# A change to a kernel

A Trainium2 kernel in raw Bass. Each change is traced through the code before it is run; then its result is given, and at the end why.

## The inputs

From the reference program:

~~~python
kernel_name = 'mk_macaron_d1_jaxref_r8_7475c8'
~~~

The reference program's inputs, by name, type and shape:

~~~text
L0_attn_x: float32 [2, 512, 256]
L0_attn_Wq: float32 [256, 128]
L0_attn_Wk: float32 [256, 128]
L0_attn_Wkg1: float32 [256, 16]
L0_attn_Wkg2: float32 [16, 128]
L0_attn_bkg2: float32 [128]
L0_attn_Wv: float32 [256, 256]
L0_attn_Wg: float32 [256, 256]
L0_attn_bg: float32 [256]
L0_attn_Wo: float32 [256, 256]
L0_attn_ln1_w: float32 [256]
L0_attn_ln2_w: float32 [256]
L0_attn_W1: float32 [256, 704]
L0_attn_W3: float32 [256, 704]
L0_attn_W2: float32 [704, 256]
L0_ffn_weight: float32 [256, 256]
L0_ffn_bias: float32 [256]
~~~

## The kernel

This version passes the check below. Parts that the changes do not touch are left out, as marked.

~~~python
from collections import Counter
from contextlib import ExitStack
import numpy as np
import concourse.bass as bass
from concourse import mybir
F32 = mybir.dt.float32
BF16 = mybir.dt.bfloat16
F16 = mybir.dt.float16
ALU = mybir.AluOpType
ACT = mybir.ActivationFunctionType
AX = mybir.AxisListType
P = 128
B, L, D = 2, 512, 256
KC = D // P
H = 16
KD = D // 2 // H
HD = D // H
RANK = 16
HID = 704
FULL = HID // P
LAST = HID - FULL * P
OCT = P // H
QMAX = 127.0
OFFSET = 1536.0
ROUND = 12582912.0 + 0x6600
EPS = 1e-5
NORMALIZER = 16.0
KSCALE = float(D // H) ** -0.5
TABLES = {"exp": "natural_log_exp_and_others", "silu": "silu_and_others"}
TILES = B * L // P
UNITS = [(0, 0, 1), (0, 1, 1), (0, 2, 2), (1, 0, 2), (1, 2, 1), (1, 3, 1)]
NU = len(UNITS)
WIDEST = P * max(count for _, _, count in UNITS)
def whole(block):
    return block.bitcast(F16).rearrange("p (n two) -> p n two", two=2)[:, :, 0]
def batch(u):
    return UNITS[u][0]
def count(u):
    return UNITS[u][2]
def width(u):
    return P * UNITS[u][2]
def first_tile(u):
    b, first, _ = UNITS[u]
    return b * (L // P) + first
def tiles_of(u):
    return first_tile(u), first_tile(u) + count(u)
def tiles(u):
    return slice(*tiles_of(u))
def tokens(u):
    return slice(P * first_tile(u), P * first_tile(u) + width(u))
def own(u):
    _, first, _ = UNITS[u]
    return slice(P * first, P * first + width(u))
ORDER = (0, 2, 4, 6, 1, 3, 5, 7)
GROUP = 4
NG = HD // GROUP
JOINED = [512 // width(u) for u in range(NU)]
SCANS = [HD // n for n in JOINED]
CONTINUED = [u for u in range(NU) if UNITS[u][1]]
SHARED = {5: 0}
BIG = 4000.0
PAIRS = 3
def stages(text):
    return [tuple(int(w) if w.isdigit() else w for w in stage.split()) for stage in text.split(",")]
STAGES = {
    "sync": stages(
        "x 0, x 1, x 2, wload kg, x 3, wload wv, x 4, wload wkq, x 5, wload wgo, wload w13, wload w2, load 0 0, "
        "load 0 2, load 0 4, load 0 6, load 0 1, load 0 3, load 0 5, load 0 7, load 1 0, load 1 2, load 1 4, load "
        "1 6, load 1 1, load 1 3, load 1 5, load 1 7, load 2 0, load 2 2, load 2 4, load 2 6, load 2 1, load 2 3, "
# ... lines 70 to 72 left out
    "gpsimd": stages(
        "bias, xb 0, xb 1, xb 2, xb 3, xs 1 0, nbz, wvc, xs 1 1, xs 1 2, nm 0, xb 4, xs 1 3, xs 1 4, nm 1, decay "
        "0, xb 5, kv 0 0, kv 0 2, kv 0 4, kv 0 6, xs 1 5, kv 0 1, nrs 3, kv 0 3, kv 0 5, nm 2, nm 3, decay 1, kv "
        "0 7, nrs 4, kv 1 0, kv 1 2, kv 1 4, kv 1 6, kv 1 1, kv 1 3, kv 1 5, kv 1 7, nm 4, decay 2, kv 2 0, kv 2 "
        "2, kv 2 4, kv 2 6, mrs 0, nrs 5, kv 2 1, kv 2 3, nm 5, skip 0, kv 2 5, kv 2 7, kv 3 0, kv 3 2, decay 3, "
        "kv 3 4, mrs 1, kv 3 6, kv 3 1, kv 3 3, kv 3 5, kv 3 7, kv 4 0, mrs 2, kv 4 2, kv 4 4, kv 4 6, kv 4 1, kv "
        "4 3, kv 4 5, kv 4 7, decay 4, kv 5 0, kv 5 2, kv 5 4, skip 1, skip 2, kv 5 6, kv 5 1, decay 5, kv 5 3, "
        "kv 5 5, kv 5 7, x2b 0, mrs 3, mrs 4, x2b 1, x2b 2, skip 3, mrs 5, skip 4, skip 5, xs 2 0, xs 2 1, xs 2 "
        "2, x2b 3, x2b 4, xs 2 3, x2b 5, xs 2 4, xs 2 5"),
    "vector": stages(
        "consts, stats 1 0, stats 1 1, wmax, wround, wqT, amax 1 0, amax 1 1, stats 1 2, stats 1 3, vsum, ffn 1 "
        "0, stats 1 4, moments 0, amax 1 2, norm1 0, amax 1 3, ffn 1 1, stats 1 5, moments 1, ffn 1 2, amax 1 4, "
        "norm1 1, moments 2, ffn 1 3, norm1 2, amax 1 5, ffn 1 4, moments 3, scan 0 0, moments 4, scan 0 1, qs 0 "
        "0, qs 0 1, scan 0 2, scan 0 3, qs 0 2, qs 0 3, ffn 1 5, carry 1 0, og 0, scan 1 0, scan 1 1, on 0, qs 1 "
        "0, qs 1 1, carry 1 1, res 0, scan 1 2, scan 1 3, qs 1 2, qs 1 3, moments 5, carry 2 0, og 1, scan 2 0, "
        "scan 2 1, on 1, scan 2 2, scan 2 3, res 1, qs 2 0, qs 2 1, carry 2 1, hid 0 0, scan 2 4, hid 0 1, scan 2 "
        "5, hid 0 2, scan 2 6, scan 2 7, qs 2 2, qs 2 3, x2 0, scan 3 0, scan 3 1, stats 2 0, og 2, on 2, qs 3 0, "
        "hid 1 0, scan 3 2, res 2, scan 3 3, hid 1 1, scan 3 4, scan 3 5, scan 3 6, qs 3 1, hid 1 2, scan 3 7, qs "
        "3 2, qs 3 3, carry 4 0, scan 4 0, x2 1, hid 2 0, carry 4 1, scan 4 1, og 3, qs 4 0, scan 4 2, hid 2 1, "
        "on 3, hid 2 2, scan 4 3, res 3, carry 5 0, carry 5 1, qs 4 1, qs 4 2, qs 4 3, stats 2 1, scan 5 0, scan "
        "5 1, og 4, x2 2, amax 2 0, on 4, stats 2 2, qs 5 0, qs 5 1, scan 5 2, res 4, hid 3 0, scan 5 3, hid 3 1, "
        "qs 5 2, qs 5 3, hid 3 2, amax 2 1, amax 2 2, og 5, on 5, x2 3, res 5, hid 4 0, hid 4 1, hid 4 2, stats 2 "
        "3, x2 4, hid 5 0, hid 5 1, stats 2 4, ffn 2 0, hid 5 2, amax 2 3, amax 2 4, ffn 2 1, x2 5, stats 2 5, "
        "ffn 2 2, amax 2 5, ffn 2 3, ffn 2 4, ffn 2 5"),
    "scalar": stages(
        "cen 1 0, cen 1 1, wround, wdiag, round 1 0, round 1 1, wqT, hws, xqT 1 0, xqT 1 1, cen 1 2, cen 1 3, cen "
        "1 4, gw, nrs 0, round 1 2, xnT 1 0, xqT 1 2, v 0, round 1 3, nrs 1, z 0, xqT 1 3, round 1 4, k 0, xnT 1 "
        "1, cen 1 5, xqT 1 4, nrs 2, k 1, z 1, v 1, a 0, xnT 1 2, table silu, g 0, g 1, g 2, round 1 5, xin 0, "
        "norm1 3, v 2, xqT 1 5, xnT 1 3, table exp, a 1, osq 0, z 2, xin 1, rstd 0, k 2, norm1 4, xin 2, xnT 1 4, "
        "k 3, z 3, sq 0, v 3, a 2, v 4, osq 1, k 4, norm2 0, z 4, rstd 1, table silu, g 3, norm1 5, xnT 2 0, g 4, "
        "silu 0 0, xnT 1 5, sq 1, xin 3, silu 0 1, silu 0 2, xin 4, table exp, a 3, v 5, k 5, norm2 1, z 5, osq "
        "2, xnT 2 1, rstd 2, table silu, silu 1 0, silu 1 1, sq 2, norm2 2, g 5, xnT 2 2, silu 1 2, silu 2 0, "
        "table exp, a 4, osq 3, table silu, silu 2 1, table exp, rstd 3, table silu, silu 2 2, table exp, a 5, "
        "cen 2 0, sq 3, norm2 3, osq 4, xin 5, xnT 2 3, cen 2 1, rstd 4, table silu, silu 3 0, sq 4, cen 2 2, "
        "norm2 4, silu 3 1, silu 3 2, osq 5, xnT 2 4, round 2 0, round 2 1, table exp, rstd 5, sq 5, table silu, "
        "silu 4 0, round 2 2, norm2 5, silu 4 1, silu 4 2, xnT 2 5, cen 2 3, xqT 2 0, xqT 2 1, silu 5 0, silu 5 "
        "1, silu 5 2, cen 2 4, round 2 3, xqT 2 2, round 2 4, cen 2 5, xqT 2 3, xqT 2 4, round 2 5, xqT 2 5"),
    "tensor": stages(
        "warm0 14, wquant, wscale, xqT 1 0, xqT 1 1, ffn 1 0, warm 5, gatew, warm 5, xnT 1 0, ffn 1 1, xqT 1 2, v "
        "0, ffn 1 2, kz 0, xqT 1 3, warm 8, xnT 1 1, ffn 1 3, q 0, xqT 1 4, kz 1, q 1, ffn 1 4, v 1, xnT 1 2, g "
        "0, g 1, g 2, v 2, xqT 1 5, xnT 1 3, kz 2, ffn 1 5, sum 0 0, sum 0 1, q 2, var 0, kz 3, wo 0, xnT 1 4, v "
        "3, sum 1 0, v 4, kz 4, sum 1 1, g 3, var 1, q 3, xnT 2 0, wo 1, g 4, xnT 1 5, up 0 0, up 0 1, up 0 2, v "
        "5, kz 5, down 0 0, down 0 1, down 0 2, sum 2 0, sum 2 1, q 4, xnT 2 1, var 2, up 1 0, wo 2, up 1 1, g 5, "
        "down 1 0, down 1 1, xnT 2 2, up 1 2, up 2 0, down 1 2, sum 3 0, sum 3 1, up 2 1, var 3, up 2 2, wo 3, q "
        "5, down 2 0, down 2 1, sum 4 0, sum 4 1, xnT 2 3, down 2 2, var 4, up 3 0, wo 4, up 3 1, up 3 2, sum 5 "
        "0, sum 5 1, xnT 2 4, down 3 0, var 5, down 3 1, down 3 2, wo 5, up 4 0, up 4 1, up 4 2, xnT 2 5, down 4 "
        "0, down 4 1, xqT 2 0, xqT 2 1, down 4 2, up 5 0, up 5 1, ffn 2 0, up 5 2, down 5 0, xqT 2 2, ffn 2 1, "
        "down 5 1, down 5 2, ffn 2 2, xqT 2 3, xqT 2 4, ffn 2 3, ffn 2 4, xqT 2 5, ffn 2 5"),
}
ROTATING = (4, 5, 6, 7)
DECAY_BANK, Q_BANK, O_BANK = 0, 1, 3
def keys_of(s):
    if s[0] in ("sum", "q", "warm", "warm0"):
        return []
    if s[0] == "wquant":
        return [("wqT", k) for k in range(KC)]
    if s[0] == "wscale":
        return [("ws",)]
    if s[0] == "up":
        return [("upa", *s[1:]), ("upb", *s[1:])]
    if s[0] == "down":
        return [("x2", s[1])]
    return [s]
def bank_plan():
# ... lines 137 to 140 left out
    for at, s in enumerate(STAGES["tensor"]):
        def idle():
            return min((number for number in ROTATING if number not in held), key=used.get)
        if s[0] == "warm":
            plan[("warm", at)] = (idle(), 0, last.get(idle()))
        for key in keys_of(s):
            n += 1
            if key not in plan:
# ... lines 149 to 151 left out
                last[number] = key
                held.add(number)
            left[key] -= 1
            used[plan[key][0]] = n
# ... lines 156 to 158 left out
PLAN = bank_plan()
def macaron_block(nc, x, w_ffn, small, gate, w_v, w_kq, w_go, w_up, w_down, out):
    ctx = ExitStack()
    with ctx:
        def sb(name, shape, dt=F32):
            return ctx.enter_context(nc.sbuf_tensor(name, shape, dt))
        def sem(name):
            return ctx.enter_context(nc.semaphore(name))
# ... lines 167 to 170 left out
        xqT = sb("xqT", [P, KC, B * L], BF16)
# ... lines 172 to 179 left out
        first = sb("first", [P, 2])
        kv = sb("kv", [P, sum(HD * width(u) for u in range(NU) if u not in SHARED)])
        qs = sb("qs", [P, 2, OCT * WIDEST])
        osq = sb("osq", [P, 2, 2 * WIDEST])
        og = sb("og", [P, 2, 2 * WIDEST])
        sil = sb("sil", [P, 2, 2 * WIDEST])
        hid = sb("hid", [P, 2, FULL * WIDEST])
        hid_last = sb("hid_last", [P, 2, WIDEST])
        wv = sb("wv", [P, KC, D])
# ... lines 189 to 210 left out
        half_exp = sb("half_exp", [P, 2, 2])
        stats = sb("stats", [P, TILES, 6])
        mv = sb("mv", [P, 3, TILES, 2])
        var = sb("var", [P, 2, TILES])
        amax = sb("amax", [P, 2, TILES])
        xs = sb("xs", [P, 2, TILES])
        inv = sb("inv", [P, 2, TILES])
        nvar = sb("nvar", [P, 2, TILES])
        nrs = sb("nrs", [P, 2, TILES])
        nm = sb("nm", [P, 2, TILES])
        ssum = sb("ssum", [P, TILES])
        mrs = sb("mrs", [P, TILES])
        bank = [ctx.enter_context(nc.psum_tensor(f"bank{i}", [P, 512], F32)) for i in range(8)]
        filled = {i: sem(f"filled{i}") for i in ROTATING}
        x_loaded = [sem(f"x_loaded{u}") for u in range(NU)]
        w_loaded = sem("w_loaded")
        small_loaded = sem("small_loaded")
        loaded = {n: sem(f"{n}_loaded") for n in ("kg", "wv", "wkq", "wgo", "wup", "w2")}
        const_step = sem("const_step")
        zeros_ready = sem("zeros_ready")
        ident16_ready = sem("ident16_ready")
        pads_ready = sem("pads_ready")
        vector_step = sem("vector_step")
        scalar_step = sem("scalar_step")
        pool_step = sem("pool_step")
        matrices_ready = sem("matrices_ready")
        wscale_ready = sem("wscale_ready")
        wq_ready = [sem(f"wq{j}_ready") for j in range(2)]
        wqT_ready = [sem(f"wqT{k}_ready") for k in range(KC)]
        diag_ready = sem("diag_ready")
# ... lines 241 to 244 left out
        nbz_ready = sem("nbz_ready")
        moments_ready = [None, sem("moments1_ready"), sem("moments2_ready")]
        centered = [None, sem("centered1"), sem("centered2")]
        amax_ready = [None, sem("amax1_ready"), sem("amax2_ready")]
        inv_ready = [None, sem("inv1_ready"), sem("inv2_ready")]
        xq_ready = [None, sem("xq1_ready"), sem("xq2_ready")]
        xqT_ready = [None, sem("xqT1_ready"), sem("xqT2_ready")]
        xs_ready = [None, sem("xs1_ready"), sem("xs2_ready")]
        ffn_done = [None, sem("ffn1_done"), sem("ffn2_done")]
        xb_ready = sem("xb_ready")
        nvar_ready = sem("nvar_ready")
        nrs_ready = [sem(f"nrs_ready{u}") for u in range(NU)]
        nm_ready = sem("nm_ready")
        xn_ready = [None] + [[sem(f"xn{st}_ready{u}") for u in range(NU)] for st in (1, 2)]
        xT_ready = [None, sem("xT1_ready"), sem("xT2_ready")]
        v_ready = sem("v_ready")
        v_spread = [[sem(f"v_spread{i}_{c}") for c in range(OCT)] for i in range(2)]
        k_ready = sem("k_ready")
        q_ready = sem("q_ready")
        lg_step = sem("lg_step")
        ln_ready = sem("ln_ready")
# ... lines 266 to 272 left out
        scanned = sem("scanned")
        carried = sem("carried")
        qs_ready = sem("qs_ready")
# ... lines 276 to 290 left out
        def emptied_by(key):
# ... lines 292 to 308 left out
            if kind == "g":
                return g_ready, u + 1
            if kind == "var":
                return on_ready, u + 1
            if kind == "wo":
                return res_ready, u + 1
            if kind in ("upa", "upb"):
                return hid_ready, PAIRS * key[1] + key[2] + 1
            if kind == "x2":
                return x2_ready, u + 1
        def to_fill(key):
            number, _, former = PLAN[key]
            if former:
                nc.tensor.wait_ge(*emptied_by(former))
                if former[0] == "kz":
                    nc.tensor.wait_ge(rl_ready, former[1] + 1)
            return bank[number], filled[number]
        def complete(eng, key):
            number, fills, _ = PLAN[key]
            eng.wait_ge(filled[number], fills)
            return bank[number]
        def rows_of(a, u):
            b, first, count = UNITS[u]
            return a[b, first * P:(first + count) * P, :].rearrange("(i p) c -> p i c", p=P)
        def all_of(a, u):
            return a[:, tiles(u), :].rearrange("p i c -> p (i c)")
        def gated(u):
            return gs[:, 2 * tokens(u).start:2 * tokens(u).stop]
        def segments(u):
            base = sum(HD * width(v) for v in range(SHARED.get(u, u)))
            return kv[:, base:base + HD * width(u)].rearrange("p (s n) -> p s n", n=width(u))
        def values(u):
            return v_sb[:, 2 * tokens(u).start:2 * tokens(u).stop]
        def nth_pair(u, c):
            return OCT * u + ORDER.index(c) + 1
        def pair(c):
            at = 2 * ORDER.index(c)
            return slice(at, at + 2)
        def quads(g):
            return slice(GROUP * g, GROUP * g + GROUP)
        def products(u, par):
            return qs[:, par, 0:OCT * width(u)].rearrange("p (s n) -> p s n", n=width(u))
        def scans_before(u):
            return sum(SCANS[:u])
        def halves_before(u):
            return 2 * sum(v < u for v in CONTINUED)
        w_gate, w_out = wgo[:, 0:2, :], wgo[:, 2:4, :]
        wk, wq = wkq[:, 0, :, :], wkq[:, 1, :, :]
        w1, w3, wl = wup[:, :, 0:FULL * P], wup[:, :, FULL * P:2 * FULL * P], wup[:, :, 2 * FULL * P:2 * HID]
        bz, lnw = smalls[:, 0:1], smalls[:, 1:5].rearrange("p (i k) -> p i k", i=2)
        bgc, half_bias = smalls[:, 5:7], smalls[:, 7:7 + D]
        block = ctx.enter_context(nc.Block())
        @block.sync
        def _(sync):
            for s in STAGES["sync"]:
                if s[0] == "x":
                    u = s[1]
                    sync.dma_start(x_in[:, tiles(u), :], rows_of(x, u)).then_inc(x_loaded[u], 16)
                elif s[0] == "wload":
# ... lines 368 to 380 left out
                elif s[0] == "load":
                    _, u, c = s
                    sync.wait_ge(v_ready, u + 1)
                    if u in SHARED and c == ORDER[0]:
                        former = SHARED[u]
                        sync.wait_ge(qs_ready, NG * (former + 1))
                        sync.wait_ge(carried, halves_before(former + 2))
                    if u >= 2:
                        sync.wait_ge(kv_ready, nth_pair(u - 2, c))
                    n = 2 * width(u)
                    src = values(u)[c::OCT, :]
                    dst = segments(u)[:, pair(c), :].rearrange("p t n -> p (t n)")
                    sync.dma_start(dst, src.unsqueeze(1).broadcast_to([H, KD, n])).then_inc(v_spread[u % 2][c], 16)
                elif s[0] == "store":
                    u = s[1]
                    sync.wait_ge(ffn_done[2], u + 1)
                    sync.dma_start(rows_of(out, u), x_in[:, tiles(u), :]).then_inc(stored, 16)
            sync.wait_ge(stored, 16 * NU)
        @block.gpsimd
        def _(pool):
# ... lines 401 to 417 left out
            def step():
                nonlocal steps
                steps += 1
                return steps
            for s in STAGES["gpsimd"]:
# ... lines 423 to 426 left out
                elif s[0] == "nbz":
                    pool.wait_ge(small_loaded, 16)
                    pool.tensor_scalar(nbz[:, :], bz[:, :], -1.0, 0.0, ALU.mult, ALU.add).then_inc(nbz_ready, 1)
                elif s[0] == "wvc":
                    pool.wait_ge(vsum_ready, 1)
# ... lines 432 to 473 left out
                elif s[0] == "kv":
                    _, u, c = s
                    T = width(u)
# ... lines 477 to 481 left out
                elif s[0] == "decay":
                    u = s[1]
                    T = width(u)
# ... lines 485 to 511 left out
        def _(act):
# ... lines 513 to 517 left out
            def step():
                nonlocal steps
                steps += 1
                return steps
            for s in STAGES["scalar"]:
# ... lines 523 to 558 left out
                elif s[0] == "xqT":
                    _, st, u = s
                    T = width(u)
# ... lines 562 to 577 left out
                elif s[0] == "xnT":
                    _, st, u = s
                    T = width(u)
# ... lines 581 to 587 left out
                elif s[0] == "z":
                    u = s[1]
                    T = width(u)
                    pb = complete(act, ("kz", u))
                    z = pb[:, T:2 * T]
                    if u == 0:
# ... lines 594 to 601 left out
                    act.activation(lg[:, u % 2, 0:T], lg[:, u % 2, 0:T], ACT.Ln, bias=1.0).then_inc(ln_ready, 1)
                elif s[0] == "a":
                    u = s[1]
                    T = width(u)
                    act.wait_ge(gl_ready, u + 1)
                    if u in CONTINUED:
                        if u - 2 in CONTINUED:
                            act.wait_ge(carried, halves_before(u - 1))
                        act.activation(first[:, u % 2:u % 2 + 1], gl_first[:, u % 2:u % 2 + 1], ACT.Exp,
                                       scale=-1.0 / NORMALIZER).then_inc(first_ready, 1)
                    if u:
                        act.wait_ge(scanned, scans_before(u))
                    decays = bank[DECAY_BANK][:, :].rearrange("p (s n) -> p s n", n=T)
                    act.activation(decays, gl[:, u % 2, 0:T].unsqueeze(1).broadcast_to([P, JOINED[u], T]), ACT.Exp,
                                   scale=-1.0 / NORMALIZER).then_inc(a_ready, 1)
                elif s[0] == "v":
                    u = s[1]
                    T = width(u)
                    pb = complete(act, s)
                    act.activation(values(u), pb[:, 0:2 * T], ACT.Copy).then_inc(v_ready, 1)
                elif s[0] == "k":
                    u = s[1]
                    T = width(u)
                    pb = complete(act, ("kz", u))
                    act.activation(k_sb[:, tokens(u)], pb[:, 0:T], ACT.Copy, scale=KSCALE).then_inc(k_ready, 1)
                elif s[0] == "xin":
# ... lines 628 to 633 left out
                elif s[0] == "g":
                    u = s[1]
                    T = width(u)
# ... lines 637 to 641 left out
                elif s[0] == "osq":
                    u = s[1]
                    T = width(u)
                    act.wait_ge(summed, 2 * (u + 1))
                    if u >= 2:
                        complete(act, ("var", u - 2))
                    act.activation(osq[:, u % 2, 0:2 * T], bank[O_BANK][:, 0:2 * T], ACT.Square).then_inc(osq_ready, 1)
                elif s[0] == "rstd":
                    u = s[1]
                    T = width(u)
                    pb = complete(act, ("var", u))
                    act.activation(pb[:, 0:T], pb[:, 0:T], ACT.Ln, bias=epsc[:, :]).then_inc(lnvar_ready, 1)
                    act.wait_ge(lnvar_ready, u + 1)
# ... lines 655 to 674 left out
                elif s[0] == "silu":
                    _, u, n = s
                    T = width(u)
# ... lines 678 to 688 left out
        def _(pe):
            def project(dst, weights, u):
                for k in range(KC):
                    mm = pe.matmul(dst, weights[k], xT[:, k, tokens(u)], start=(k == 0), stop=(k == KC - 1))
                return mm
            for at, s in enumerate(STAGES["tensor"]):
# ... lines 695 to 726 left out
                elif s[0] in ("xqT", "xnT"):
                    kind, st, u = s
                    T = width(u)
# ... lines 730 to 734 left out
                    for k in range(KC):
                        for i in range(count(u)):
                            to = pb[:, k * T + i * P:k * T + i * P + P]
                            block = cen[:, first_tile(u) + i, k * P:k * P + P]
                            if kind == "xqT":
                                mm = pe.matmul(to, whole(block), ident16[:, :], start=True, stop=True)
                            else:
                                mm = pe.transpose(to, block, ident[:, :])
                    mm.then_inc(full, 1)
                elif s[0] == "ffn":
                    _, st, u = s
                    if st == 1 and u == 0:
# ... lines 747 to 750 left out
                    for i in range(count(u)):
                        rows = slice(tokens(u).start + i * P, tokens(u).start + i * P + P)
                        for k in range(KC):
                            mm = pe.matmul(pb[:, i * D:i * D + D], xqT[:, k, rows], wqT[:, k, :],
                                           start=(k == 0), stop=(k == KC - 1))
                    mm.then_inc(full, 1)
                elif s[0] == "kz":
                    u = s[1]
                    T = width(u)
# ... lines 760 to 762 left out
                    pb, full = to_fill(s)
                    project(pb[:, T:2 * T], [gw[:, k, :] for k in range(KC)], u)
                    project(pb[:, 0:T], [wk[:, k, :] for k in range(KC)], u).then_inc(full, 1)
                elif s[0] == "v":
                    u = s[1]
                    T = width(u)
                    pe.wait_ge(wv_ready, 2)
                    pe.wait_ge(xT_ready[1], u + 1)
                    pb, full = to_fill(s)
                    for t in range(2):
                        mm = project(pb[:, t * T:t * T + T], [wv[:, k, t * P:t * P + P] for k in range(KC)], u)
                    mm.then_inc(full, 1)
                elif s[0] == "q":
                    u = s[1]
                    T = width(u)
                    pe.wait_ge(xT_ready[1], u + 1)
                    pe.wait_ge(loaded["wkq"], 16)
                    if u >= 2:
                        pe.wait_ge(qs_ready, NG * (u - 1))
                    project(bank[Q_BANK + u % 2][:, 0:T], [wq[:, k, :] for k in range(KC)], u).then_inc(q_ready, 1)
                elif s[0] == "g":
                    u = s[1]
                    T = width(u)
                    pe.wait_ge(loaded["wgo"], 16)
                    pe.wait_ge(xT_ready[1], u + 1)
                    pb, full = to_fill(s)
                    for t in range(2):
                        mm = project(pb[:, t * T:t * T + T], [w_gate[:, k, t * P:t * P + P] for k in range(KC)], u)
                    mm.then_inc(full, 1)
                elif s[0] == "sum":
                    _, u, par = s
                    T = width(u)
                    if u == 0 and par == 0:
                        pe.wait_ge(matrices_ready, 3)
                    if u and par == 0:
                        pe.wait_ge(og_ready, u)
                    pe.wait_ge(qs_ready, NG * u + 2 * (par + 1))
                    for i in range(GROUP):
                        mm = pe.matmul(bank[O_BANK][32 * i:32 * i + 32, 0:2 * T], pick[:, par, :],
                                       products(u, par)[:, 2 * i:2 * i + 2, :].rearrange("p t n -> p (t n)"),
                                       start=(par == 0), stop=(par == 1), tile_position=(0, 32 * i))
                    mm.then_inc(summed, 1)
                elif s[0] == "var":
                    u = s[1]
                    T = width(u)
# ... lines 808 to 813 left out
                elif s[0] == "wo":
                    u = s[1]
                    T = width(u)
# ... lines 817 to 819 left out
                    for i in range(count(u)):
                        for t in range(2):
                            mm = pe.matmul(pb[:, i * D:i * D + D], og[:, u % 2, t * T + i * P:t * T + i * P + P],
                                           w_out[:, t, :], start=(t == 0), stop=(t == 1))
                    mm.then_inc(full, 1)
                elif s[0] == "up":
                    _, u, n = s
                    T = width(u)
# ... lines 828 to 838 left out
                elif s[0] == "down":
                    _, u, n = s
                    T = width(u)
# ... lines 842 to 860 left out
        def _(dve):
            steps = 0
            def step():
                nonlocal steps
                steps += 1
                return steps
            def moments(src, which, u, done):
                for i in range(*tiles_of(u)):
                    ins = dve.bn_stats(stats[:, i, :], src[:, i, :])
                ins.then_inc(vector_step, 1)
                dve.wait_ge(vector_step, step())
                for i in range(*tiles_of(u)):
                    ins = dve.bn_aggr(mv[:, which, i, :], stats[:, i, :])
                ins.then_inc(done, 1)
            for s in STAGES["vector"]:
                if s[0] == "consts":
# ... lines 877 to 881 left out
                    dve.tensor_scalar(headmean[:, H:P].rearrange("p (m h) -> p m h", h=H),
                                      headmean[:, 0:H].unsqueeze(1).broadcast_to([P, OCT - 1, H]), 1.0 / HD, None,
                                      ALU.mult).then_inc(vector_step, 1)
                    dve.wait_ge(vector_step, step())
                    dve.tensor_copy(headmean[:, 0:H], headmean[:, H:2 * H]).then_inc(matrices_ready, 1)
# ... lines 887 to 903 left out
                elif s[0] == "wqT":
                    pb = complete(dve, ("wqT", 1))
                    dve.tensor_scalar(wqT[:, 1, :], pb[:, 0:D], -OFFSET, None, ALU.add).then_inc(wqT_ready[1], 1)
                elif s[0] == "vsum":
                    dve.wait_ge(loaded["wv"], 16)
# ... lines 909 to 912 left out
                    dve.wait_ge(vector_step, step())
                    dve.tensor_scalar(vsum[:, :], vsum[:, :], -1.0 / HD, None, ALU.mult).then_inc(vsum_ready, 1)
                elif s[0] == "stats":
                    _, st, u = s
# ... lines 917 to 929 left out
                elif s[0] == "xqT":
                    _, st, u = s
                    T = width(u)
                    pb = complete(dve, s)
                    dve.tensor_scalar(xqT[:, :, tokens(u)], pb[:, 0:KC * T].rearrange("p (k n) -> p k n", k=KC),
                                      -OFFSET, None, ALU.add).then_inc(xqT_ready[st], 1)
                elif s[0] == "xnT":
                    _, st, u = s
                    T = width(u)
# ... lines 939 to 945 left out
                elif s[0] == "v":
                    u = s[1]
                    T = width(u)
                    pb = complete(dve, s)
                    dve.tensor_copy(values(u), pb[:, 0:2 * T]).then_inc(v_ready, 1)
                elif s[0] == "amax":
# ... lines 952 to 955 left out
                    dve.wait_ge(amax_ready[st], u + 1)
                    dve.reciprocal(inv[:, st - 1, tiles(u)], amax[:, st - 1, tiles(u)]).then_inc(vector_step, 1)
                    dve.wait_ge(vector_step, step())
                    dve.tensor_scalar(inv[:, st - 1, tiles(u)], inv[:, st - 1, tiles(u)], -QMAX, -EPS ** -0.5 * 1e12,
                                      ALU.mult, ALU.max).then_inc(inv_ready[st], 1)
                elif s[0] == "round":
                    _, st, u = s
# ... lines 963 to 967 left out
                elif s[0] == "ffn":
# ... lines 969 to 973 left out
                    for i in range(count(u)):
                        tile = first_tile(u) + i
                        ins = dve.scalar_tensor_tensor(out=pb[:, i * D:i * D + D], in0=pb[:, i * D:i * D + D],
                                                       scalar=xs[:, st - 1, tile:tile + 1], in1=half_ws[:, :],
                                                       op0=ALU.mult, op1=ALU.mult)
                    ins.then_inc(vector_step, 1)
                    dve.wait_ge(vector_step, step())
                    if st == 1:
                        dve.wait_ge(xb_ready, u + 1)
                        base, dst = x1, x1
                    else:
                        dve.wait_ge(x2b_ready, u + 1)
                        base, dst = xin, x_in
                    dve.tensor_tensor(all_of(dst, u), all_of(base, u), pb[:, 0:count(u) * D], ALU.add
                                      ).then_inc(ffn_done[st], 1)
                elif s[0] == "moments":
                    u = s[1]
                    dve.wait_ge(ffn_done[1], u + 1)
                    moments(x1, 1, u, vector_step)
                    dve.wait_ge(vector_step, step())
                    dve.tensor_scalar(nvar[:, 0, tiles(u)], mv[:, 1, tiles(u), 1], EPS, None, ALU.add)
                    dve.tensor_scalar(nvar[:, 1, tiles(u)], mv[:, 1, tiles(u), 1], 1.0 + EPS, EPS * EPS,
                                      ALU.mult, ALU.add).then_inc(nvar_ready, 1)
                elif s[0] == "norm1":
                    u = s[1]
                    dve.wait_ge(nrs_ready[u], 1)
                    for i in range(*tiles_of(u)):
                        ins = dve.tensor_scalar(cen[:, i, :], x1[:, i, :], mv[:, 1, i, 0:1],
                                                nrs[:, 1, i:i + 1], ALU.subtract, ALU.mult)
                    ins.then_inc(xn_ready[1][u], 1)
                elif s[0] == "carry":
                    _, u, half = s
                    cols = slice(half * HD // 2, (half + 1) * HD // 2)
                    dve.wait_ge(first_ready, CONTINUED.index(u) + 1)
                    dve.wait_ge(kv_ready, OCT * u + OCT // 2 * (half + 1))
                    dve.wait_ge(scanned, scans_before(u - 1) + SCANS[u - 1] // 2 * (half + 1))
                    dve.scalar_tensor_tensor(out=segments(u)[:, cols, 0], in0=segments(u - 1)[:, cols, width(u - 1) - 1],
                                             scalar=first[:, u % 2:u % 2 + 1], in1=segments(u)[:, cols, 0],
                                             op0=ALU.mult, op1=ALU.add).then_inc(carried, 1)
                elif s[0] == "scan":
                    _, u, g = s
                    n = JOINED[u]
                    dve.wait_ge(a_ready, u + 1)
                    if u in CONTINUED:
                        dve.wait_ge(carried, halves_before(u) + 2 * g // SCANS[u] + 1)
                    else:
                        dve.wait_ge(kv_ready, OCT * u + n // 2 * (g + 1))
                    slot = segments(u)[:, n * g:n * g + n, :].rearrange("p s n -> p (s n)")
                    dve.tensor_tensor_scan(slot, bank[DECAY_BANK][:, :], slot, 0.0, ALU.mult, ALU.add
                                           ).then_inc(scanned, 1)
                elif s[0] == "qs":
                    _, u, g = s
                    T = width(u)
                    par, half = divmod(g, 2)
                    dve.wait_ge(q_ready, u + 1)
                    dve.wait_ge(scanned, scans_before(u) + SCANS[u] // NG * (g + 1))
                    if u:
                        dve.wait_ge(summed, 2 * u - 1 + par)
                    query = bank[Q_BANK + u % 2][:, 0:T].unsqueeze(1).broadcast_to([P, GROUP, T])
                    dve.tensor_tensor(products(u, par)[:, quads(half), :], segments(u)[:, quads(g), :], query,
                                      ALU.mult).then_inc(qs_ready, 1)
                elif s[0] == "og":
                    u = s[1]
                    T = width(u)
                    if u >= 2:
                        complete(dve, ("wo", u - 2))
                    dve.wait_ge(osq_ready, u + 1)
                    dve.wait_ge(g_ready, u + 1)
                    dve.tensor_tensor(og[:, u % 2, 0:2 * T], gated(u), bank[O_BANK][:, 0:2 * T], ALU.mult
                                      ).then_inc(og_ready, 1)
                elif s[0] == "on":
                    u = s[1]
                    T = width(u)
                    dve.wait_ge(rstd_ready, u + 1)
                    dve.wait_ge(og_ready, u + 1)
                    number, _, _ = PLAN[("var", u)]
                    rstd = bank[number][:, 0:T].unsqueeze(1).broadcast_to([P, 2, T])
                    rows = og[:, u % 2, 0:2 * T].rearrange("p (t n) -> p t n", t=2)
                    dve.tensor_tensor(rows, rows, rstd, ALU.mult).then_inc(on_ready, 1)
                elif s[0] == "res":
                    u = s[1]
                    pb = complete(dve, ("wo", u))
                    dve.wait_ge(xin_ready, u + 1)
                    dve.tensor_tensor(all_of(xin, u), all_of(xin, u), pb[:, 0:count(u) * D], ALU.add
                                      ).then_inc(res_ready, 1)
                elif s[0] == "hid":
                    _, u, n = s
                    T = width(u)
                    i = PAIRS * u + n
                    if u >= 2:
                        complete(dve, ("x2", u - 2))
                    dve.wait_ge(silu_ready, i + 1)
                    pb = complete(dve, ("upb", u, n))
                    if n < PAIRS - 1:
                        dve.tensor_tensor(hid[:, u % 2, 2 * n * T:2 * n * T + 2 * T], sil[:, i % 2, 0:2 * T],
                                          pb[:, 0:2 * T], ALU.mult).then_inc(hid_ready, 1)
                    else:
                        pa = complete(dve, ("upa", u, n))
                        dve.tensor_tensor(hid[:, u % 2, 2 * n * T:2 * n * T + T], sil[:, i % 2, 0:T], pb[:, 0:T], ALU.mult)
                        dve.tensor_tensor(hid_last[LAST:P, u % 2, 0:T], sil[LAST:P, i % 2, T:2 * T],
                                          pa[LAST:P, T:2 * T], ALU.mult).then_inc(hid_ready, 1)
                elif s[0] == "x2":
                    u = s[1]
                    pb = complete(dve, ("x2", u))
                    dve.wait_ge(skip_ready, u + 1)
                    dve.tensor_tensor(all_of(x1, u), all_of(x1, u), pb[:, 0:count(u) * D], ALU.add
                                      ).then_inc(x2_ready, 1)
def rows(w):
    return w.reshape(-1, P, w.shape[1]).transpose(1, 0, 2)
def by_column(w):
    return w.reshape(-1, H, HD).transpose(0, 2, 1).reshape(-1, D)
def by_halves(w):
    return w.reshape(-1, H, 2, OCT).transpose(0, 2, 1, 3).reshape(-1, D)
# ... lines 1087 to 1089 left out
    cut = FULL * P
# ... lines 1091 to 1094 left out
    up = [L0_attn_W1[:, :cut], L0_attn_W3[:, :cut], L0_attn_W1[:, cut:], L0_attn_W3[:, cut:]]
    down = np.concatenate([L0_attn_W2[:cut], L0_attn_W2[cut:], L0_attn_W2[cut:]], axis=0)
# ... lines 1097 to 1108 left out
def kernel(**inputs):
    import concourse.bacc as bacc
    from concourse.bass_utils import run_bass_kernel_spmd
    nc = bacc.Bacc("TRN2", target_bir_lowering=False, num_devices=1)
    arrays = laid_out(**{name: np.asarray(a) for name, a in inputs.items()})
    args = [nc.dram_tensor(name, a.shape, mybir.dt.from_np(a.dtype), kind="ExternalInput").ap()
            for name, a in arrays.items()]
    out = nc.dram_tensor("out", (B, L, D), F32, kind="ExternalOutput").ap()
    macaron_block(nc, *args, out)
    r = run_bass_kernel_spmd(nc, [arrays], core_ids=[0])
    return r.results[0]["out"]
~~~

## The check

Each version is built for the chip and then run in the instruction-level simulator with its race detector on. The run must end, and the outputs must be finite and agree with the reference within bounds. A version can fail by a data race, a semaphore race, a deadlock, NaN or inf, wrong values, a read of memory that it has not written, or a refusal by the build. The simulator fills memory that was never written with NaN and refuses most reads of bytes that still belong to an earlier tile.

## Change 1, to the kernel above

~~~diff
--- before.py
+++ after.py
@@ -54,7 +54,7 @@
 ORDER = (0, 2, 4, 6, 1, 3, 5, 7)
 GROUP = 4
 NG = HD // GROUP
-JOINED = [512 // width(u) for u in range(NU)]
+JOINED = [(1024 if u else 512) // width(u) for u in range(NU)]
 SCANS = [HD // n for n in JOINED]
 CONTINUED = [u for u in range(NU) if UNITS[u][1]]
 SHARED = {5: 0}
@@ -83,17 +83,15 @@
         "consts, stats 1 0, stats 1 1, wmax, wround, wqT, amax 1 0, amax 1 1, stats 1 2, stats 1 3, vsum, ffn 1 "
         "0, stats 1 4, moments 0, amax 1 2, norm1 0, amax 1 3, ffn 1 1, stats 1 5, moments 1, ffn 1 2, amax 1 4, "
         "norm1 1, moments 2, ffn 1 3, norm1 2, amax 1 5, ffn 1 4, moments 3, scan 0 0, moments 4, scan 0 1, qs 0 "
-        "0, qs 0 1, scan 0 2, scan 0 3, qs 0 2, qs 0 3, ffn 1 5, carry 1 0, og 0, scan 1 0, scan 1 1, on 0, qs 1 "
-        "0, qs 1 1, carry 1 1, res 0, scan 1 2, scan 1 3, qs 1 2, qs 1 3, moments 5, carry 2 0, og 1, scan 2 0, "
-        "scan 2 1, on 1, scan 2 2, scan 2 3, res 1, qs 2 0, qs 2 1, carry 2 1, hid 0 0, scan 2 4, hid 0 1, scan 2 "
-        "5, hid 0 2, scan 2 6, scan 2 7, qs 2 2, qs 2 3, x2 0, scan 3 0, scan 3 1, stats 2 0, og 2, on 2, qs 3 0, "
-        "hid 1 0, scan 3 2, res 2, scan 3 3, hid 1 1, scan 3 4, scan 3 5, scan 3 6, qs 3 1, hid 1 2, scan 3 7, qs "
-        "3 2, qs 3 3, carry 4 0, scan 4 0, x2 1, hid 2 0, carry 4 1, scan 4 1, og 3, qs 4 0, scan 4 2, hid 2 1, "
-        "on 3, hid 2 2, scan 4 3, res 3, carry 5 0, carry 5 1, qs 4 1, qs 4 2, qs 4 3, stats 2 1, scan 5 0, scan "
-        "5 1, og 4, x2 2, amax 2 0, on 4, stats 2 2, qs 5 0, qs 5 1, scan 5 2, res 4, hid 3 0, scan 5 3, hid 3 1, "
-        "qs 5 2, qs 5 3, hid 3 2, amax 2 1, amax 2 2, og 5, on 5, x2 3, res 5, hid 4 0, hid 4 1, hid 4 2, stats 2 "
-        "3, x2 4, hid 5 0, hid 5 1, stats 2 4, ffn 2 0, hid 5 2, amax 2 3, amax 2 4, ffn 2 1, x2 5, stats 2 5, "
-        "ffn 2 2, amax 2 5, ffn 2 3, ffn 2 4, ffn 2 5"),
+        "0, qs 0 1, scan 0 2, scan 0 3, qs 0 2, qs 0 3, ffn 1 5, carry 1 0, og 0, scan 1 0, on 0, qs 1 0, carry 1 "
+        "1, res 0, scan 1 1, qs 1 1, moments 5, carry 2 0, og 1, scan 2 0, on 1, scan 2 1, res 1, qs 2 0, qs 2 1, "
+        "carry 2 1, hid 0 0, hid 0 1, scan 2 2, hid 0 2, scan 2 3, qs 2 2, qs 2 3, x2 0, scan 3 0, stats 2 0, og "
+        "2, on 2, qs 3 0, hid 1 0, res 2, scan 3 1, hid 1 1, scan 3 2, qs 3 1, hid 1 2, scan 3 3, qs 3 2, qs 3 3, "
+        "carry 4 0, x2 1, hid 2 0, carry 4 1, scan 4 0, og 3, hid 2 1, on 3, hid 2 2, scan 4 1, res 3, carry 5 0, "
+        "carry 5 1, qs 4 0, qs 4 1, stats 2 1, scan 5 0, og 4, x2 2, amax 2 0, on 4, stats 2 2, qs 5 0, res 4, "
+        "hid 3 0, scan 5 1, hid 3 1, qs 5 1, hid 3 2, amax 2 1, amax 2 2, og 5, on 5, x2 3, res 5, hid 4 0, hid 4 "
+        "1, hid 4 2, stats 2 3, x2 4, hid 5 0, hid 5 1, stats 2 4, ffn 2 0, hid 5 2, amax 2 3, amax 2 4, ffn 2 1, "
+        "x2 5, stats 2 5, ffn 2 2, amax 2 5, ffn 2 3, ffn 2 4, ffn 2 5"),
     "scalar": stages(
         "cen 1 0, cen 1 1, wround, wdiag, round 1 0, round 1 1, wqT, hws, xqT 1 0, xqT 1 1, cen 1 2, cen 1 3, cen "
         "1 4, gw, nrs 0, round 1 2, xnT 1 0, xqT 1 2, v 0, round 1 3, nrs 1, z 0, xqT 1 3, round 1 4, k 0, xnT 1 "
@@ -120,7 +118,8 @@
         "down 5 1, down 5 2, ffn 2 2, xqT 2 3, xqT 2 4, ffn 2 3, ffn 2 4, xqT 2 5, ffn 2 5"),
 }
 ROTATING = (4, 5, 6, 7)
-DECAY_BANK, Q_BANK, O_BANK = 0, 1, 3
+Q_BANK, O_BANK = 2, 3
+PARTS = [min(NG, SCANS[u]) for u in range(NU)]
 def keys_of(s):
     if s[0] in ("sum", "q", "warm", "warm0"):
         return []
@@ -220,7 +219,8 @@
         nm = sb("nm", [P, 2, TILES])
         ssum = sb("ssum", [P, TILES])
         mrs = sb("mrs", [P, TILES])
-        bank = [ctx.enter_context(nc.psum_tensor(f"bank{i}", [P, 512], F32)) for i in range(8)]
+        decay = ctx.enter_context(nc.psum_tensor("bank_decay", [P, 1024], F32))
+        bank = [None, None] + [ctx.enter_context(nc.psum_tensor(f"bank{i}", [P, 512], F32)) for i in range(2, 8)]
         filled = {i: sem(f"filled{i}") for i in ROTATING}
         x_loaded = [sem(f"x_loaded{u}") for u in range(NU)]
         w_loaded = sem("w_loaded")
@@ -352,6 +352,8 @@
             return sum(SCANS[:u])
         def halves_before(u):
             return 2 * sum(v < u for v in CONTINUED)
+        def queries(u):
+            return bank[Q_BANK][:, 0:width(u)]
         w_gate, w_out = wgo[:, 0:2, :], wgo[:, 2:4, :]
         wk, wq = wkq[:, 0, :, :], wkq[:, 1, :, :]
         w1, w3, wl = wup[:, :, 0:FULL * P], wup[:, :, FULL * P:2 * FULL * P], wup[:, :, 2 * FULL * P:2 * HID]
@@ -611,7 +613,7 @@
                                        scale=-1.0 / NORMALIZER).then_inc(first_ready, 1)
                     if u:
                         act.wait_ge(scanned, scans_before(u))
-                    decays = bank[DECAY_BANK][:, :].rearrange("p (s n) -> p s n", n=T)
+                    decays = decay[:, 0:JOINED[u] * T].rearrange("p (s n) -> p s n", n=T)
                     act.activation(decays, gl[:, u % 2, 0:T].unsqueeze(1).broadcast_to([P, JOINED[u], T]), ACT.Exp,
                                    scale=-1.0 / NORMALIZER).then_inc(a_ready, 1)
                 elif s[0] == "v":
@@ -777,9 +779,9 @@
                     T = width(u)
                     pe.wait_ge(xT_ready[1], u + 1)
                     pe.wait_ge(loaded["wkq"], 16)
-                    if u >= 2:
-                        pe.wait_ge(qs_ready, NG * (u - 1))
-                    project(bank[Q_BANK + u % 2][:, 0:T], [wq[:, k, :] for k in range(KC)], u).then_inc(q_ready, 1)
+                    if u:
+                        pe.wait_ge(qs_ready, NG * u)
+                    project(queries(u), [wq[:, k, :] for k in range(KC)], u).then_inc(q_ready, 1)
                 elif s[0] == "g":
                     u = s[1]
                     T = width(u)
@@ -1019,19 +1021,21 @@
                     else:
                         dve.wait_ge(kv_ready, OCT * u + n // 2 * (g + 1))
                     slot = segments(u)[:, n * g:n * g + n, :].rearrange("p s n -> p (s n)")
-                    dve.tensor_tensor_scan(slot, bank[DECAY_BANK][:, :], slot, 0.0, ALU.mult, ALU.add
+                    dve.tensor_tensor_scan(slot, decay[:, 0:n * width(u)], slot, 0.0, ALU.mult, ALU.add
                                            ).then_inc(scanned, 1)
                 elif s[0] == "qs":
                     _, u, g = s
                     T = width(u)
-                    par, half = divmod(g, 2)
+                    columns = HD // PARTS[u]
+                    par, half = divmod(columns * g, OCT)
                     dve.wait_ge(q_ready, u + 1)
-                    dve.wait_ge(scanned, scans_before(u) + SCANS[u] // NG * (g + 1))
+                    dve.wait_ge(scanned, scans_before(u) + -(-SCANS[u] * (g + 1) // PARTS[u]))
                     if u:
                         dve.wait_ge(summed, 2 * u - 1 + par)
-                    query = bank[Q_BANK + u % 2][:, 0:T].unsqueeze(1).broadcast_to([P, GROUP, T])
-                    dve.tensor_tensor(products(u, par)[:, quads(half), :], segments(u)[:, quads(g), :], query,
-                                      ALU.mult).then_inc(qs_ready, 1)
+                    query = queries(u).unsqueeze(1).broadcast_to([P, columns, T])
+                    dve.tensor_tensor(products(u, par)[:, half:half + columns, :],
+                                      segments(u)[:, columns * g:columns * g + columns, :], query,
+                                      ALU.mult).then_inc(qs_ready, NG // PARTS[u])
                 elif s[0] == "og":
                     u = s[1]
                     T = width(u)
~~~

### Trace

1. The hunks in order.
- `JOINED` becomes `(1024 if u else 512) // width(u)`. `SCANS` follows from it.
- The vector stage list has fewer scans and fewer `qs` stages for units 1 to 5, and their places move.
- `DECAY_BANK` goes, `Q_BANK` becomes 2, and `PARTS` is new.
- PSUM: `decay` is [P, 1024] F32, and `bank` keeps entries 2 to 7.
- `queries(u)` is new and always names `bank[Q_BANK]`.
- Stage `a` writes `decay[:, 0:JOINED[u] * T]`.
- Stage `q` waits `qs_ready >= NG * u` for every u above 0 and writes `queries(u)`.
- `scan` reads `decay`. `qs` uses `columns`, a rounded-up wait, and increments by `NG // PARTS[u]`.
- The sync, gpsimd, scalar and tensor stage lists are not altered.

2. Sizes. Widths are 128, 128, 256, 256, 128, 128. `JOINED` is 4, 8, 4, 4, 8, 8. With HD = 16, `SCANS` is 4, 2, 4, 4, 2, 2, and `PARTS` is the same. The vector list holds `scan 0 0..3`, `scan 1 0..1`, `scan 2 0..3`, `scan 3 0..3`, `scan 4 0..1`, `scan 5 0..1`. Its `qs` stages have the same counts, so the lists agree with the constants.

3. Does PSUM still fit? `decay` takes 4096 bytes per partition and six banks take 6 * 2048 = 12288, in sum 16384, which is the whole 16 KiB. The first allocation covers two banks and each later one covers one bank. Space closes.

4. Are the operands legal? `decay` is written by ScalarE and read by VectorE, both in fp32. The one-bank limit concerns a matmul output, and no matmul writes `decay`. The Trainium skill's page "Advanced Engine Details and Errata" says that trn2 allows one instruction to read several PSUM banks; for a write it does not say. For u = 0 the range is 0:512, and for the rest 0:1024, both filled by `a` before `a_ready`. In `scan` only `decay` lies in PSUM among the tensor inputs, since `slot` is in SBUF.

5. Does a scan of unit 1 cover the columns its carry prepared? For g = 0, `n * g:n * g + n` is 0:8, and the wait is `carried >= 0 + 0 + 1`. `carry 1 0` covers columns 0:8 and waits `kv_ready >= 8 + 4`. For g = 1, columns 8:16 need `carried >= 2`. For unit 2, g = 2 needs `carried >= 2 + 1 + 1 = 4`, placed after `carry 2 1`. Unit 3 at g = 3 needs `kv_ready >= 24 + 8`. For unit 5, g = 1 needs 6 + 1 + 1 = 8, the last carry. These agree.

6. Do the `qs` pieces and counts agree with `sum`? For u = 1, columns = 8 and `divmod(8 * g, 8)` gives (0, 0) and (1, 0). Each adds 2, so `qs_ready` reads 6 and 8, as `NG * u + 2 * (par + 1)` asks. For u = 2, columns = 4 gives (0, 0), (0, 4), (1, 0), (1, 4), each adding 1, from 8 to 12. The total is 4 per unit, so `load 5 0`, which waits `qs_ready >= 4` and `carried >= 2`, still guards unit 0's region. The scan wait reduces to `scans_before(u) + g + 1`. The `summed` wait for par of the former unit is 2u - 1 + par, which is right.

7. Is the single query bank safe against overwrite? `q u` writes bank 2 after `qs_ready >= 4u`, that is after all of unit u - 1's `qs`. That closes the overwrite. The price is that `q 1` now waits `qs_ready >= 4`, where before it waited for nothing from `qs` (`if u >= 2`). Can that wait be met at its place in the tensor list?

8. The tensor list reads `... ffn 1 3, q 0, xqT 1 4, kz 1, q 1, ffn 1 4, v 1, xnT 1 2, g 0 ...`. `pe.wait_ge(qs_ready, 4)` stands in PE's stream at `q 1`, so `ffn 1 4` and `v 1` are issued only after it. `qs_ready` is incremented only in vector's `qs` branch, so 4 needs `qs 0 0` to `qs 0 3`.

9. What do those need? The vector list has `scan 0 0` before `qs 0 0`, and `qs 0 0` waits `scanned >= 1`. `scan 0 0` waits `a_ready >= 1`. `a_ready` is incremented by scalar's stage `a 0`.

10. What does `a 0` stand behind? The scalar list reads `nrs 2, k 1, z 1, v 1, a 0`. `k 1` and `z 1` use `("kz", 1)`, which PE fills before `q 1`, so they can run. `v 1` runs `pb = complete(act, s)`, which waits on `filled[number]` for the fill of key `("v", 1)`. PE alone makes that fill at its stage `v 1`, by `mm.then_inc(full, 1)`, after `q 1`.

11. The cycle is therefore: PE `q 1` waits for `qs 0 3`; that stands behind `scan 0 0`; that waits for `a 0`; that stands behind scalar `v 1`; that waits for PE `v 1`; that stands behind PE `q 1`. Could a later fill of the same bank meet the wait early? `fills` is a count of fills in PE order, and no fill after `q 1` is issued. `bank_plan` is partly left out, but it walks `STAGES["tensor"]` in order and counts fills from it, so the threshold cannot be reached by earlier fills of a correct plan.

12. A second loop runs beside it. Vector's `ffn 1 4` precedes `scan 0 0` and consumes PE's `ffn 1 4`, also behind `q 1`. Its wait lies in left-out lines, so it is support only. Did the old code avoid both? There `q 1` wrote bank 2 with no `qs_ready` wait, and `q 2` waited for 4 at a place after `sum 0 1`, where unit 0's products were already needed. For the new code `q 2` asks 8 at a place before `sum 1 0`, which would also need checking, but PE does not get there.

13. The remaining place is `bank[0]` and `bank[1]` being None. Printed lines use `bank[O_BANK]`, `bank[Q_BANK]` and rotating numbers from 4 up. Left-out lines may hold more uses and are not guessed at.

14. Weighing: the arithmetic, ranges and PSUM space hold. The circular wait of step 11 does not depend on timing and comes early, before unit 0's first scan. No race or wrong value is shown ahead of it. The forecast is that the engines stop with PE at `q 1`, scalar at `v 1`, and vector at or before `scan 0 0`.

Verdict before the run: it deadlocks (chance of passing: 3 in 100).

### Result

The version deadlocked.

~~~text
DeadlockException: Deadlock detected!
simulate(): machine quiescent with 26 timeline(s) still parked — deadlock:
  core 0 I-1186: parked on SemWait { wait: SyncWait { sync_type: semaphore, id: 206, ant_name: Some("qs_ready"), wait_mode: sem_ge_imm, wait_value: Some(4), wait_reg: None }, receive_overhead_ns: 29 }
  core 0 I-1976: parked on SemWait { wait: SyncWait { sync_type: semaphore, id: 102, ant_name: Some("filled6"), wait_mode: sem_ge_imm, wait_value: Some(5), wait_reg: None }, receive_overhead_ns: 11 }
  core 0 I-338: parked on SemWait { wait: SyncWait { sync_type: semaphore, id: 154, ant_name: Some("nvar_ready"), wait_mode: sem_ge_imm, wait_value: Some(4), wait_reg: None }, receive_overhead_ns: 35 }
  core 0 I-718: parked on SemWait { wait: SyncWait { sync_type: semaphore, id: 103, ant_name: Some("filled7"), wait_mode: sem_ge_imm, wait_value: Some(5), wait_reg: None }, receive_overhead_ns: 8 }
[cut]
~~~

## Trying a fix

Step 11 found it: the wait on `qs_ready` for 4 is `q 1`'s; `nvar_ready` at 4 needs `moments 3`, behind the `ffn 1 4` of step 12. `q 2` to `q 5` also stand too early. Each `q u` belongs after `sum` u-1's second half.

~~~diff
--- before.py
+++ after.py
@@ -108,10 +108,10 @@
     "tensor": stages(
         "warm0 14, wquant, wscale, xqT 1 0, xqT 1 1, ffn 1 0, warm 5, gatew, warm 5, xnT 1 0, ffn 1 1, xqT 1 2, v "
-        "0, ffn 1 2, kz 0, xqT 1 3, warm 8, xnT 1 1, ffn 1 3, q 0, xqT 1 4, kz 1, q 1, ffn 1 4, v 1, xnT 1 2, g "
-        "0, g 1, g 2, v 2, xqT 1 5, xnT 1 3, kz 2, ffn 1 5, sum 0 0, sum 0 1, q 2, var 0, kz 3, wo 0, xnT 1 4, v "
-        "3, sum 1 0, v 4, kz 4, sum 1 1, g 3, var 1, q 3, xnT 2 0, wo 1, g 4, xnT 1 5, up 0 0, up 0 1, up 0 2, v "
-        "5, kz 5, down 0 0, down 0 1, down 0 2, sum 2 0, sum 2 1, q 4, xnT 2 1, var 2, up 1 0, wo 2, up 1 1, g 5, "
-        "down 1 0, down 1 1, xnT 2 2, up 1 2, up 2 0, down 1 2, sum 3 0, sum 3 1, up 2 1, var 3, up 2 2, wo 3, q "
-        "5, down 2 0, down 2 1, sum 4 0, sum 4 1, xnT 2 3, down 2 2, var 4, up 3 0, wo 4, up 3 1, up 3 2, sum 5 "
+        "0, ffn 1 2, kz 0, xqT 1 3, warm 8, xnT 1 1, ffn 1 3, q 0, xqT 1 4, kz 1, ffn 1 4, v 1, xnT 1 2, g "
+        "0, g 1, g 2, v 2, xqT 1 5, xnT 1 3, kz 2, ffn 1 5, sum 0 0, sum 0 1, q 1, var 0, kz 3, wo 0, xnT 1 4, v "
+        "3, sum 1 0, v 4, kz 4, sum 1 1, q 2, g 3, var 1, xnT 2 0, wo 1, g 4, xnT 1 5, up 0 0, up 0 1, up 0 2, v "
+        "5, kz 5, down 0 0, down 0 1, down 0 2, sum 2 0, sum 2 1, q 3, xnT 2 1, var 2, up 1 0, wo 2, up 1 1, g 5, "
+        "down 1 0, down 1 1, xnT 2 2, up 1 2, up 2 0, down 1 2, sum 3 0, sum 3 1, q 4, up 2 1, var 3, up 2 2, wo 3, "
+        "down 2 0, down 2 1, sum 4 0, sum 4 1, q 5, xnT 2 3, down 2 2, var 4, up 3 0, wo 4, up 3 1, up 3 2, sum 5 "
         "0, sum 5 1, xnT 2 4, down 3 0, var 5, down 3 1, down 3 2, wo 5, up 4 0, up 4 1, up 4 2, xnT 2 5, down 4 "
         "0, down 4 1, xqT 2 0, xqT 2 1, down 4 2, up 5 0, up 5 1, ffn 2 0, up 5 2, down 5 0, xqT 2 2, ffn 2 1, "
~~~

Each `sum` with par 1 of unit u - 1 already waits `qs_ready >= NG * u`, so the following `q u` adds no new wait. Its result comes before the vector stages that need it, and before the same unit's `xnT 2`. `keys_of` gives `q` no key, so the printed rotation is unchanged. Still untested are the two-bank `decay` write, the wider scans and the left-out waits; these leave a modest risk. Chance of passing: 86 in 100.

The patched version passed the check.

The run confirms that the move ends the deadlock, with the two-bank `decay` intact; the patched version was not run on a chip. It cures the fault within the change. "`q 2` to `q 5` also stand too early" is false for `q 5`: it stood after `wo 3`, and no printed line makes `qs 4 1` need a later PE stage. A version with `q 5` left there was not run, and left-out lines could still bear on it.

## Why change 1 failed

An in-order engine must not wait for a count whose producers need its own later stages; the rule follows from the stage lists and `pe.wait_ge(qs_ready, NG * u)`. In the first kernel, `if u >= 2` and the two banks `Q_BANK + u % 2` let `q 1` go without this wait.

A chip would be harmed too: the Trainium skill's page "Debugging Trainium Hangs" lists unsatisfiable semaphore waits as a cause of hangs (not run).

The trace in hindsight. The forecast was right. Steps 8 to 11 decided it.

Step 1 is false in "fewer `qs` stages for units 1 to 5": units 2 and 3 keep four each, and only units 1, 4 and 5 fall, from four to two. Nothing rested on it.

Step 12 left its second loop as support over left-out waits; the `nvar_ready` park fits it. Its doubt about `q 2` was sound: that stage asks 8 ahead of `var 0`, while vector has `on 0` before `qs 1 0`, so it would also stop (not run). The patched version lacks this, with `q 2` after `sum 1 1`. Step 11 leaned on a plan partly left out.

To carry over. When a wait is added or raised in an in-order stage list, as here where two alternating buffers become one, follow that wait from its place in the list through the other engines, and see whether any producer it needs stands behind it.
